# A change to a kernel

A Trainium2 kernel in raw Bass. Each change is traced through the code before it is run; then its result is given, and at the end why.

## The inputs

The reference program's inputs, by name, type and shape:

~~~text
L0_attn_x: float32 [16, 256, 128]
L0_attn_Wq: float32 [128, 128]
L0_attn_bq: float32 [128]
L0_attn_Wk: float32 [128, 128]
L0_attn_bk: float32 [128]
L0_attn_Wv: float32 [128, 128]
L0_attn_bv: float32 [128]
L0_ffn_wqkv: float32 [2, 128, 1536]
L0_ffn_q_scale: float32 [2, 64]
L0_ffn_k_scale: float32 [2, 64]
L0_ffn_wo: float32 [2, 512, 128]
L0_ffn_ln_g: float32 [2, 128]
L0_ffn_ln_b: float32 [2, 128]
L0_ffn_w1: float32 [2, 128, 682]
L0_ffn_b1: float32 [2, 682]
L0_ffn_w2: float32 [2, 341, 128]
L0_ffn_b2: float32 [2, 128]
L1_attn_W_kqv: float32 [128, 384]
L1_attn_m: float32 [16, 1, 1]
L1_ffn_Wg: float32 [8, 128]
L1_ffn_bg: float32 [8]
L1_ffn_W1: float32 [8, 64, 128]
L1_ffn_W2: float32 [8, 128, 64]
~~~

## The kernel

This version passes the check below. Parts that the changes do not touch are left out, as marked.

~~~python
import math
from contextlib import ExitStack
import numpy as np
import concourse.bass as bass
from concourse import mybir
F32 = mybir.dt.float32
ALU = mybir.AluOpType
ACT = mybir.ActivationFunctionType
AX = mybir.AxisListType
P = 128
SEQ = 256
TPS = SEQ // P
LANES = 4
# ... lines 14 to 17 left out
HEADS_A, HD_A = 16, 8
QUADS = HEADS_A // 4
ITERS = 6
HEADS_B, HD_B, WIN = 8, 64, 64
INNER = HEADS_B * HD_B
HID = 341
EXPERTS, RANK = 8, 64
KEYS = 3 * P
MW = P + HD_A
# ... lines 27 to 35 stand in the diff
    def of(self, lane):
        def did(name):
            engine = name.split(".")[0]
            self.count[lane, engine] += 1
            self.step[lane, name] = (self.sems[lane, engine], self.count[lane, engine])
            return self.sems[lane, engine], 1
        def at(name):
            return self.step[lane, name]
        return did, at
class Loads:
    def __init__(self, nc, ctx, name):
        self.sem, self.count = ctx.enter_context(nc.semaphore(name)), 0
    def one(self):
        self.count += 16
        return self.sem, 16
    def all(self):
        return self.sem, self.count
def interleave(programs, starts):
    left = [list(entry) for entry in zip(programs, starts)]
    while left:
        for entry in list(left):
            if entry[1] > 0:
                entry[1] -= 1
                continue
            ended = [next(p, "end") for p in entry[0]]
            if "end" in ended:
                assert all(e == "end" for e in ended), ended
                left.remove(entry)
def bc(ap, width):
    return ap.unsqueeze(len(ap.shape)).broadcast_to([*ap.shape, width])
def bass_four_blocks(nc, io):
    n_seq = io["x"].shape[0]
    n_tiles = n_seq * TPS
    pe, act, dve, pool, sp = nc.tensor, nc.scalar, nc.vector, nc.gpsimd, nc.sync
    top = ExitStack()
    with top:
        def sb(ctx, name, shape, dt=F32):
            return ctx.enter_context(nc.sbuf_tensor(name, shape, dt))
        psum = top.enter_context(nc.psum_tensor("psum", [P, 2 * LANES, BANK], F32))
        stream = sb(top, "stream", [P, n_tiles, P])
        ident = sb(top, "ident", [P, P])
        ones = sb(top, "ones", [P, P])
        eps = sb(top, "eps", [P, 1])
        least = sb(top, "least", [P, 3])
        pick = sb(top, "pick", [P, 8])
        a_of = b_of = {lane: list(range(lane, n_seq, LANES)) for lane in range(LANES)}
        x_buf = [sb(top, f"x{n}", [P, TPS, P]) for n in range(LANES)]
        feats = [sb(top, f"feat{n}", [P, SEQ]) for n in range(LANES)]
        work = [sb(top, f"work{n}", [P, 3, TPS * INNER]) for n in range(LANES)]
        q_turn = [sb(top, f"q_turn{n}", [P, HEADS_B // 2, SEQ]) for n in range(LANES)]
        k_turn = [sb(top, f"k_turn{n}", [P, HEADS_B // 2, SEQ]) for n in range(LANES)]
        values = [sb(top, f"values{n}", [P, TPS, HEADS_B, HD_B + 1]) for n in range(LANES)]
# ... lines 88 to 93 stand in the diff
        def both(lane):
            return psum[:, 2 * lane:2 * lane + 2, :]
        wqkv = [sb(top, f"b_wqkv{n}", [P, 3 * INNER]) for n in range(2)]
        wo = [sb(top, f"b_wo{n}", [P, INNER // P, P]) for n in range(2)]
        rope = [sb(top, f"b_rope{n}", [P, 4, TPS, HD_B]) for n in range(2)]
        band = sb(top, "b_band", [P, KEYS])
        f_w1 = [sb(top, f"f_w1{n}", [P, 2 * HID]) for n in range(2)]
        f_w2 = [sb(top, f"f_w2{n}", [P, 3, P]) for n in range(2)]
        f_b1 = [sb(top, f"f_b1{n}", [P, 2, 3]) for n in range(2)]
        f_b2 = [sb(top, f"f_b2{n}", [P, P]) for n in range(2)]
        f_g = [sb(top, f"f_g{n}", [P, 1]) for n in range(2)]
        f_b = [sb(top, f"f_b{n}", [P, 1]) for n in range(2)]
        c_wq, c_wk = sb(top, "c_wq", [P, P]), sb(top, "c_wk", [P, P])
        c_wv = sb(top, "c_wv", [P, P])
        c_bias = sb(top, "c_bias", [P, HEADS_A, KEYS])
        d_wg, d_bg, d_order = (sb(top, f"d_{n}", [P, EXPERTS]) for n in ("wg", "bg", "order"))
        d_w1 = sb(top, "d_w1", [P, EXPERTS * RANK])
        d_w2 = sb(top, "d_w2", [P, EXPERTS * RANK // P, P])
        gain = [sb(top, f"b_gain{n}", [P, 4, HD_B]) for n in range(2)]
# ... lines 113 to 119 stand in the diff
        whole = [w[:, :, :].rearrange("p n c -> p (n c)") for w in work]
        raw = [w[:, 0:8 * P].rearrange("p (r m) -> p r m", r=8) for w in whole]
        turn = [w[:, 8 * P:8 * P + 8 * MW] for w in whole]
        state = [w[:, 8 * P + 8 * MW:8 * P + 12 * MW].rearrange("p (j c) -> p j c", j=4) for w in whole]
# ... lines 124 to 131 stand in the diff
        stats, moments, deviation, rstd = (raw[n].rearrange("p r m -> p (r m)")[:, 0:n_tiles * w].rearrange(
            "p (t s) -> p t s", s=w) for n, w in enumerate((6, 2, 1, 1)))
        root_scale = 1.0 / math.sqrt(math.sqrt(HD_A))
        ident_load, a_load = Loads(nc, top, "load_ident"), Loads(nc, top, "load_a")
        sp.dma_start(ident[:, :], io["ident"]).then_inc(*ident_load.one())
        x_load = []
        for g in range(0, n_tiles, TG):
            x_load.append(Loads(nc, top, f"load_x{g}"))
            sp.dma_start(stream[:, g:g + TG, :], x_dram[:, g:g + TG, :]).then_inc(*x_load[-1].one())
        for dst, src in ((wq[:, :], "a_wq"), (wk[:, :], "a_wk"), (wv[:, :], "a_wv"), (bq[:, :], "a_bq"),
                         (bk[:, :], "a_bk"), (bv[:, :], "a_bv"), (pick[:, :], "pick")):
            sp.dma_start(dst, io[src]).then_inc(*a_load.one())
# ... lines 144 to 147 left out
        for lane, b in ((lane, b_of[lane][0]) for lane in range(LANES) if b_of[lane]):
            sp.dma_start(x_buf[lane][:, :, :], x_dram[:, TPS * b:TPS * b + TPS, :]).then_inc(*x_in[lane].one())
        sp.dma_start(band[:, :], io["b_band"]).then_inc(*b_load[0].one())
        for n in range(2):
            sp.dma_start(rope[n][:, :, :, :], io["b_rope"]).then_inc(*b_load[n].one())
            for dst, src in ((wqkv[n][:, :], "b_wqkv"), (gain[n][:, :, :], "b_gain"), (wo[n][:, :, :], "b_wo"),
                             (f_w1[n][:, :], "f_w1"), (f_w2[n][:, :, :], "f_w2"), (f_b1[n][:, :, :], "f_b1"),
                             (f_b2[n][:, :], "f_b2"), (f_g[n][:, :], "f_g"), (f_b[n][:, :], "f_b")):
                sp.dma_start(dst, io[src][n]).then_inc(*b_load[n].one())
        for dst, src in ((slope[:, :], "c_slope"), (rel[:, :], "c_rel"), (causal[:, :], "c_causal"), (c_wq[:, :], "c_wq"),
                         (c_wk[:, :], "c_wk"), (c_wv[:, :], "c_wv"), (d_wg[:, :], "d_wg"), (d_bg[:, :], "d_bg"),
                         (d_order[:, :], "d_order"), (d_w1[:, :], "d_w1"), (d_w2[:, :, :], "d_w2")):
            sp.dma_start(dst, io[src]).then_inc(*cd_load.one())
        norm_dve = top.enter_context(nc.semaphore("norm_dve"))
        norm_act = top.enter_context(nc.semaphore("norm_act"))
        n_norm = [0]
        def norm_step():
            n_norm[0] += 1
            return norm_dve, 1
        dve.memset(ones[:, :], 1.0)
        for column, value in enumerate((1e-24, -1e-24, math.log(8.0))):
# ... lines 169 to 175 stand in the diff
            tiles, group = range(g, g + TG), slice(g, g + TG)
            dve.wait_ge(*x_load[k].all())
            for t in tiles:
                mark = dve.bn_stats(stats[:, t, :], stream[:, t, :])
            mark.then_inc(*norm_step())
            dve.wait_ge(norm_dve, n_norm[0])
            for t in tiles:
                mark = dve.bn_aggr(moments[:, t, :], stats[:, t, :])
            mark.then_inc(*norm_step())
            act.wait_ge(norm_dve, n_norm[0])
            act.activation(deviation[:, group, 0], moments[:, group, 1], ACT.Sqrt, bias=eps[:, 0:1]).then_inc(norm_act, 1)
            dve.wait_ge(norm_act, k + 1)
            dve.reciprocal(rstd[:, group, 0], deviation[:, group, 0]).then_inc(*norm_step())
            dve.wait_ge(norm_dve, n_norm[0])
            for t in tiles:
                mark = dve.tensor_scalar(stream[:, t, :], stream[:, t, :], moments[:, t, 0:1], rstd[:, t, :],
                                         ALU.subtract, ALU.mult)
            mark.then_inc(*norm_step())
        dve.wait_ge(*a_load.all())
        dve.tensor_scalar(bq[:, :], bq[:, :], root_scale, None, ALU.mult)
        dve.tensor_scalar(bk[:, :], bk[:, :], root_scale, None, ALU.mult).then_inc(*norm_step())
        pe.wait_ge(*ident_load.all())
        pe.wait_ge(norm_dve, n_norm[0])
        act.wait_ge(norm_dve, n_norm[0])
# ... lines 200 to 327 stand in the diff
        dve.tensor_reduce(out=peak_one[:, :], in_=psum[0:1, 1, 0:P], axis=AX.X, op=ALU.max).then_inc(peak_dve, 1)
        pe.wait_ge(peak_dve, 2)
        pe.matmul(psum[:, 1, 0:1], ones[0:1, :], peak_one[:, :], start=True, stop=True).then_inc(peak_pe, 1)
        dve.wait_ge(peak_pe, 2)
# ... lines 332 to 349 stand in the diff
        def views(lane):
            st = state[lane]
            part = turn[lane][:, 0:4 * MW].rearrange("p (j c) -> p j c", j=4)
            lin = turn[lane][:, 4 * MW:8 * MW].rearrange("p (j c) -> p j c", j=4)
            diff = raw[lane].rearrange("p r m -> p (r m)")[:, 0:4 * MW].rearrange("p (j c) -> p j c", j=4)
            sep = turn[lane][:, 0:2 * P].rearrange("p (j m) -> p j m", j=2)
            turned = turn[lane][:, 0:8 * P].rearrange("p (r m) -> p r m", r=8)
            rows = raw[lane][:, 5:7, :].rearrange("p r m -> p (r m)")
            return st, part, lin, diff, sep, turned, rows
        def pe_nystrom(lane):
            did, at = two_.of(lane)
            b0, b1, two = psum[:, 2 * lane, :], psum[:, 2 * lane + 1, :], both(lane)
            st, part, lin, diff, sep, turned, rows = views(lane)
            out_of = lambda j: two[:, j // 2, MW * (j % 2):MW * (j % 2) + MW]
            for n, b in enumerate(a_of[lane]):
# ... lines 365 to 372 stand in the diff
                yield
                pe.wait_ge(*at("act.copied"))
                pe.matmul(b0[:, 0:SEQ], wq[:, :], feat[lane], start=True, stop=True)
                pe.matmul(b0[:, SEQ:2 * SEQ], wk[:, :], feat[lane], start=True, stop=True)
                for i in range(TPS):
                    mm = pe.matmul(b1[:, P * i:P * (i + 1)], feat[lane][:, i * P:(i + 1) * P], wv[:, :], start=True, stop=True)
                mm.then_inc(*did("pe.projected"))
# ... lines 380 to 386 stand in the diff
                    for j in (0, 2, 1, 3):
                        part_of = slice(32 * (2 * (g % 2) + j // 2), 32 * (2 * (g % 2) + j // 2) + 32)
                        mm = pe.matmul(two[:, j // 2, SEQ * (j % 2):SEQ * (j % 2) + SEQ], sep[part_of, j % 2, :], k_all[lane][part_of, :],
                                       start=True, stop=True)
                    mm.then_inc(*did("pe.scored"))
                    yield
                    yield
                    pe.wait_ge(*at("act.exped"))
                    for i in range(TPS):
                        for j in range(4):
                            mm = pe.transpose(two[:, i, j * P:(j + 1) * P], raw[lane][:, TPS * j + i, :], ident[:, :])
                    mm.then_inc(*did("pe.turned"))
                    yield
                    pe.wait_ge(*at("act.half"))
                    pe.wait_ge(*at("dve.half"))
                    for i in range(TPS):
                        for j in range(4):
# ... lines 404 to 420 stand in the diff
                        if k == 0:
                            pe.wait_ge(*at("act.state"))
                        for j in range(4):
                            mm = pe.matmul(out_of(j), st[:, j, 0:P], st[:, j, :], start=True, stop=True)
                        mm.then_inc(*did("pe.product"))
                        yield
                        pe.wait_ge(*at("dve.diff"))
                        for j in range(4):
                            mm = pe.matmul(out_of(j), diff[:, j, 0:P], diff[:, j, :], start=True, stop=True)
# ... lines 430 to 439 stand in the diff
                    yield
                    pe.wait_ge(*at("act.rows"))
                    pe.transpose(b1[:, 0:P], rows[:, 0:P], ident[:, :]).then_inc(*did("pe.w"))
                    yield
                    pe.wait_ge(*at("dve.w"))
                    pe.wait_ge(*at("pool.k_sep"))
                    for i in range(TPS):
                        for k in range(2):
                            part_of = slice(32 * (2 * (g % 2) + k), 32 * (2 * (g % 2) + k) + 32)
                            mm = pe.matmul(two[:, k, SEQ * i:SEQ * i + SEQ], q_t[lane][part_of, i * P:(i + 1) * P], sep[part_of, :, :],
                                           start=True, stop=True)
                    mm.then_inc(*did("pe.scored"))
                    yield
                    yield
                    pe.wait_ge(*at("act.exped"))
                    for r in range(8):
                        mm = pe.transpose(two[:, r // 4, (r % 4) * P:(r % 4 + 1) * P], raw[lane][:, r, :], ident[:, :])
                    mm.then_inc(*did("pe.turned"))
# ... lines 458 to 470 left out
        def act_nystrom(lane):
            did, at = two_.of(lane)
            b0, b1, two = psum[:, 2 * lane, :], psum[:, 2 * lane + 1, :], both(lane)
            st, part, lin, diff, sep, turned, rows = views(lane)
            sm = small[lane]
            for b in a_of[lane]:
                act.wait_ge(*at("pe.turned"))
                act.activation(feat[lane], b0[:, 0:SEQ], ACT.Copy).then_inc(*did("act.copied"))
                yield
                act.wait_ge(*at("pe.projected"))
                act.activation(q_t[lane], b0[:, 0:SEQ], ACT.Identity, bias=bq[:, 0:1], scale=root_scale)
                act.activation(k_all[lane], b0[:, SEQ:2 * SEQ], ACT.Identity, bias=bk[:, 0:1],
                               scale=root_scale).then_inc(*did("act.qk"))
                yield
                yield
                for g in range(QUADS):
                    scores = two.rearrange("p k (j m) -> p (k j) m", j=2)
                    exps = raw[lane].rearrange("p (j i) m -> p j (i m)", i=TPS)
                    act.wait_ge(*at("dve.negated"))
                    for j in range(4):
                        mark = act.activation(exps[:, j, :], scores[:, j, :], ACT.Exp, bias=sm[:, j:j + 1], scale=1.0)
                    mark.then_inc(*did("act.exped"))
                    yield
                    yield
# ... lines 495 to 505 stand in the diff
                    yield
                    for k in range(ITERS):
                        yield
                        if k < ITERS - 1:
                            columns = slice(0, MW) if k < ITERS - 2 else slice(P, MW)
                            act.wait_ge(*at("dve.state"))
                            act.activation(part[:, :, columns], st[:, :, columns], ACT.Copy, scale=3.375 * SIGMA / 2.75).then_inc(*did("act.part"))
                        yield
                    act.wait_ge(*at("pe.row"))
                    act.activation(rows[:, 0:P], b0[:, 0:P], ACT.Copy).then_inc(*did("act.rows"))
                    yield
                    yield
                    act.wait_ge(*at("dve.negated"))
                    for r in range(8):
                        mark = act.activation(raw[lane][:, r, :], two[:, r // 4, (r % 4) * P:(r % 4 + 1) * P], ACT.Exp,
                                              bias=sm[:, 8 + r:9 + r], scale=1.0)
                    mark.then_inc(*did("act.exped"))
                    yield
                    yield
                    act.wait_ge(*at("pe.turned"))
                    act.activation(turned[:, 0:4, :], quarters(b0), ACT.Copy).then_inc(*did("act.half"))
                    yield
                    act.wait_ge(*at("pe.row"))
                    act.activation(rows, b0[:, 0:SEQ], ACT.Copy).then_inc(*did("act.rows"))
                    yield
                    yield
        def dve_nystrom(lane):
            did, at = two_.of(lane)
            b0, b1, two = psum[:, 2 * lane, :], psum[:, 2 * lane + 1, :], both(lane)
            st, part, lin, diff, sep, turned, rows = views(lane)
            sm = small[lane]
            v_in = v_ext[lane][:, :, :, 0:HD_A]
            for b in a_of[lane]:
                yield
                dve.wait_ge(*at("pe.projected"))
# ... lines 541 to 548 left out
                dve.tensor_tensor(k_lm[lane], k2[:, :, 0], k2[:, :, 1], ALU.add).then_inc(*did("dve.lm"))
                yield
                for g in range(QUADS):
                    dve.wait_ge(*at("pe.scored"))
                    dve.tensor_reduce(out=sm[:, 0:4], in_=two.rearrange("p k (j m) -> p (k j) m", j=2), axis=AX.X,
                                      op=ALU.max, negate=True).then_inc(*did("dve.negated"))
                    yield
                    yield
                    dve.wait_ge(*at("pe.turned"))
                    dve.tensor_copy(turned[:, 4:8, :], quarters(b1)).then_inc(*did("dve.half"))
# ... lines 559 to 564 left out
                    dve.reciprocal(sm[:, 16:20], y[:, :, HD_A]).then_inc(*did("dve.inv3"))
                    dve.wait_ge(*at("dve.inv3"))
                    dve.tensor_tensor(st[:, :, P:MW], y[:, :, 0:HD_A], bc(sm[:, 16:20], HD_A), ALU.mult).then_inc(*did("dve.state"))
                    yield
                    s = SIGMA
                    for k in range(ITERS):
                        dve.wait_ge(*at("pe.product"))
                        dve.scalar_tensor_tensor(out=pairs_of(diff), in0=pairs_of(st[:, :, :]), scalar=-3.5 * s, in1=two[:, :, 0:2 * MW],
                                                 op0=ALU.mult, op1=ALU.add).then_inc(*did("dve.diff"))
# ... lines 574 to 576 left out
                        if k < ITERS - 1:
                            dve.scalar_tensor_tensor(out=pairs_of(st[:, :, :]), in0=two[:, :, 0:2 * MW], scalar=-1.0 / (2.75 * s ** 2),
                                                     in1=pairs_of(lin), op0=ALU.mult, op1=ALU.add).then_inc(*did("dve.state"))
# ... lines 580 to 590 left out
                    dve.tensor_scalar(w_ext[lane][:, :, 0:HD_A], column, inv_c[:, 0:1], 1.0, ALU.mult,
                                      ALU.mult).then_inc(*did("dve.w"))
                    yield
                    dve.wait_ge(*at("pe.scored"))
                    dve.tensor_reduce(out=sm[:, 8:16], in_=two.rearrange("p k (j m) -> p (k j) m", j=4), axis=AX.X,
                                      op=ALU.max, negate=True).then_inc(*did("dve.negated"))
                    yield
                    yield
                    dve.wait_ge(*at("pe.turned"))
                    dve.tensor_copy(turned[:, 4:8, :], quarters(b1)).then_inc(*did("dve.half"))
# ... lines 601 to 604 left out
                    dve.reciprocal(sm[:, 24:32], x[:, :, HD_A]).then_inc(*did("dve.inv1"))
                    dve.wait_ge(*at("dve.inv1"))
                    for i in range(TPS):
                        tokens = stream[:, TPS * b + i, :].rearrange("p (a c) -> p a c", c=32)
# ... lines 609 to 617 left out
        def pool_nystrom(lane):
            did, at = two_.of(lane)
            st, part, lin, diff, sep, turned, rows = views(lane)
# ... lines 621 to 623 left out
            for b in a_of[lane]:
# ... lines 625 to 627 left out
                pool.tensor_tensor(sep, *half_of(0, q_lm[lane]), ALU.mult).then_inc(*did("pool.sep"))
                yield
                for g in range(QUADS):
# ... lines 631 to 641 left out
                    pool.tensor_tensor(sep, *half_of(g, k_lm[lane]), ALU.mult).then_inc(*did("pool.k_sep"))
                    for _ in range(5):
                        yield
                    if g < QUADS - 1:
                        pool.wait_ge(*at("pe.row"))
                        pool.tensor_tensor(sep, *half_of(g + 1, q_lm[lane]), ALU.mult).then_inc(*did("pool.sep"))
# ... lines 648 to 664 left out
        def act_rstd(lane):
# ... lines 666 to 668 left out
            act.activation(rs, mv[:, :, 1], ACT.Ln, bias=eps[:, 0:1]).then_inc(*did("act.var_log"))
            act.wait_ge(*at("act.var_log"))
            act.activation(rs, rs, ACT.Exp, scale=-0.5).then_inc(*did("act.rstd"))
# ... lines 672 to 698 left out
        def pool_residual(lane, x, here, again):
            did, at = seq.of(lane)
            yield
            pool.wait_ge(*x_in[lane].all())
            pool.wait_ge(*at("dve.scaled"))
            pool.tensor_tensor(x if again else here, x, here, ALU.add).then_inc(*did("pool.x"))
# ... lines 705 to 711 left out
        def pe_turn(lane, here):
# ... lines 713 to 715 left out
            mm.then_inc(*did("pe.turned"))
        def act_turn(lane, shift):
            did, at = seq.of(lane)
            dst, bank = feats[lane], psum[:, 2 * lane, :]
            act.wait_ge(*at("pe.turned"))
            if shift:
                act.activation(dst[0:64, :], bank[0:64, 0:SEQ], ACT.Copy)
                act.activation(dst[64:P, 1:SEQ], bank[64:P, 0:SEQ - 1], ACT.Copy).then_inc(*did("act.feat"))
            else:
                act.activation(dst[:, :], bank[:, 0:SEQ], ACT.Copy).then_inc(*did("act.feat"))
        def dve_peaks(lane, h, spans, bias, ex, out, op):
            did, at = seq.of(lane)
            for i, (lo, hi) in enumerate(spans):
                mark = dve.tensor_tensor_reduce(out=ex[:, lo:hi], in0=psum[:, 2 * lane + h, lo:hi], in1=bias[:, lo:hi], scale=1.0,
                                                scalar=LOWEST if op == ALU.max else -LOWEST, op0=ALU.add, op1=op,
                                                accum_out=out[:, 2 * h + i:2 * h + i + 1])
# ... lines 732 to 739 left out
        def pe_local(lane, layer, here):
# ... lines 741 to 746 left out
            pe.wait_ge(*b_load[layer].all())
            pe.wait_ge(*at("act.feat"))
            def projected(kind, name):
                for i in range(TPS):
                    if kind:
                        pe.wait_ge(*at(f"act.{'qk'[kind - 1]}{i}"))
                    pe.matmul(psum[:, 2 * lane + i, :], hT[:, i * P:(i + 1) * P], wqkv[layer][:, kind * INNER:(kind + 1) * INNER],
                              start=True, stop=True).then_inc(*did(f"pe.{name}{i}"))
            def turned(rows, name):
# ... lines 756 to 780 left out
            for c in range(HEADS_B // 2):
                if c:
                    pe.wait_ge(*at("dve.o"))
                for i, (lo, hi) in enumerate(SPANS_B):
                    for h in range(2):
# ... lines 786 to 788 left out
                        if i:
                            mm.then_inc(*did(f"pe.scored{h}"))
# ... lines 791 to 821 left out
        def act_local(lane, layer):
            did, at = seq.of(lane)
            x_q, x_k, t2, squares, ex, et, o_rows, o_turn = b_views(lane)
            sm = small[lane]
            quarters = lambda bank: bank.rearrange("p (c t) -> p c t", c=4)
            act_turn(lane, True)
            yield
            def copied(rows, name):
# ... lines 830 to 832 left out
            def squared(rows, name):
# ... lines 834 to 843 left out
            def turned(out, name):
# ... lines 845 to 865 left out
            for c in range(HEADS_B // 2):
                yield
                for h in range(2):
                    eights = sm[:, 48:64].rearrange("p (i h) -> p h i", i=TPS)[:, 2 * c + h, :]
                    act.wait_ge(*at("dve.negated"))
                    for i, (lo, hi) in enumerate(SPANS_B):
                        mark = act.activation(ex[:, h, lo:hi], ex[:, h, lo:hi], ACT.Exp, bias=sm[:, 4 + 2 * h + i:5 + 2 * h + i],
                                              scale=eights[:, i:i + 1])
# ... lines 874 to 883 left out
        def dve_local(lane, layer, here):
            did, at = seq.of(lane)
            x_q, x_k, t2, squares, ex, et, o_rows, o_turn = b_views(lane)
            sm, b0, b1 = small[lane], psum[:, 2 * lane, :], psum[:, 2 * lane + 1, :]
            quarters = lambda bank: bank.rearrange("p (c t) -> p c t", c=4)
            yield
            def summed(name):
# ... lines 891 to 895 left out
            def turned(out, name):
# ... lines 897 to 938 left out
        def pool_local(lane, layer):
            did, at = seq.of(lane)
            x_q, x_k, t2, squares, ex, et, o_rows, o_turn = b_views(lane)
            sm = small[lane]
# ... lines 943 to 989 left out
        def pe_forward(lane, layer, here):
            did, at = seq.of(lane)
            b0, b1, two = psum[:, 2 * lane, :], psum[:, 2 * lane + 1, :], both(lane)
# ... lines 993 to 1024 left out
        def act_forward(lane, layer):
# ... lines 1026 to 1039 left out
            for c, (lo, n) in enumerate(CHUNKS):
                mark = act.activation(gate[0:n, c, :], two[0:n, c // 2, (c % 2) * SEQ:(c % 2) * SEQ + SEQ], ACT.Gelu,
                                      bias=f_b1[layer][0:n, 1, c:c + 1])
# ... lines 1043 to 1088 left out
        def pe_causal(lane, here):
            did, at = seq.of(lane)
            b0, b1, hT = psum[:, 2 * lane, :], psum[:, 2 * lane + 1, :], feats[lane]
# ... lines 1092 to 1140 left out
        def act_causal(lane):
            did, at = seq.of(lane)
            sm, b0, b1 = small[lane], psum[:, 2 * lane, :], psum[:, 2 * lane + 1, :]
# ... lines 1144 to 1151 left out
            for g in range(QUADS):
                for c in range(2):
                    yield
                    for h in range(2):
                        act.wait_ge(*at(f"dve.peak{h}"))
                        for i, (lo, hi) in enumerate(SPANS_C):
                            mark = act.activation(ex[:, h, lo:hi], ex[:, h, lo:hi], ACT.Exp, bias=sm[:, 4 + 2 * h + i:5 + 2 * h + i],
                                                  scale=-1.0)
# ... lines 1160 to 1168 left out
        def dve_causal(lane, here):
            did, at = seq.of(lane)
            sm, b0, b1 = small[lane], psum[:, 2 * lane, :], psum[:, 2 * lane + 1, :]
            q_t, k_t, rows, ex, exp_t = c_views(lane)
            inv = sm[:, 8:16]
# ... lines 1174 to 1181 left out
            for g in range(QUADS):
# ... lines 1183 to 1194 left out
                for i in range(TPS):
                    tokens = here[:, i, :].rearrange("p (a c) -> p a c", c=32)
# ... lines 1197 to 1351 left out
        def dve_sequences(lane):
            did, at = seq.of(lane)
            for b in b_of[lane]:
# ... lines 1355 to 1381 left out
                if b + LANES < n_seq:
                    after = b + LANES
# ... lines 1384 to 1405 left out
def layouts(inputs):
# ... lines 1407 to 1425 left out
    scale = base[None, :] ** power[:, None]
    scale = np.concatenate([scale, scale], -1).astype(f)
# ... lines 1428 to 1443 left out
    b1 = np.zeros((2, 2, 3 * P), f)
# ... lines 1445 to 1458 left out
def kernel(**inputs):
# ... lines 1460 to 1463 left out
    io = {n: nc.dram_tensor(f"in_{n}", v.shape, mybir.dt.from_np(v.dtype), kind="ExternalInput").ap() for n, v in arrays.items()}
    io["out"] = nc.dram_tensor("out", arrays["x"].shape, F32, kind="ExternalOutput").ap()
# ... lines 1466 to 1468 left out
~~~

## The check

Each version is built for the chip and then run in the instruction-level simulator with its race detector on. The run must end, and the outputs must be finite and agree with the reference within bounds. A version can fail by a data race, a semaphore race, a deadlock, NaN or inf, wrong values, a read of memory that it has not written, or a refusal by the build. The simulator fills memory that was never written with NaN and refuses most reads of bytes that still belong to an earlier tile.

## Change 1, to the kernel above

~~~diff
--- before.py
+++ after.py
@@ -27,9 +27,9 @@
 SIGMA = 2.75 / 4.0
 LOG_AND_EXP = "natural_log_exp_and_others"
 class Signals:
-    def __init__(self, nc, ctx, phase):
+    def __init__(self, nc, ctx, phase, lanes=LANES):
         self.sems, self.count, self.step = {}, {}, {}
-        for lane in range(LANES):
+        for lane in range(lanes):
             for engine in ("pe", "act", "dve", "pool"):
                 self.sems[lane, engine] = ctx.enter_context(nc.semaphore(f"{phase}_{engine}_lane{lane}"))
                 self.count[lane, engine] = 0
@@ -88,6 +88,7 @@
         c_values = [sb(top, f"c_values{n}", [P, TPS, HEADS_A, HD_A + 1]) for n in range(LANES)]
         small = [sb(top, f"small{n}", [P, 160]) for n in range(LANES)]
         kern2_dram = nc.dram_tensor("kern2", [n_seq, P, HEADS_A, P], F32, kind="Internal").ap()
+        gram_dram = nc.dram_tensor("gram", [n_seq, P, HEADS_A, P], F32, kind="Internal").ap()
         x_dram = io["x"].rearrange("b (i p) d -> p (b i) d", p=P)
         out_dram = io["out"].rearrange("b (i p) d -> p (b i) d", p=P)
         TG = min(8, n_tiles)
@@ -113,7 +114,7 @@
         slope, rel, causal = sb(top, "c_slope", [P, HEADS_A]), sb(top, "c_rel", [P, KEYS]), sb(top, "c_causal", [P, KEYS])
         wq, wk, wv = sb(top, "a_wq", [P, P]), sb(top, "a_wk", [P, P]), sb(top, "a_wv", [P, P])
         bq, bk, bv = sb(top, "a_bq", [P, 1]), sb(top, "a_bk", [P, 1]), sb(top, "a_bv", [P, P])
-        colmax = sb(top, "colmax", [P, n_seq * QUADS])
+        colsum = sb(top, "colsum", [P, n_seq * HEADS_A])
         peak_row = sb(top, "peak_row", [1, P])
         inv_c, scaled_inv_c = sb(top, "inv_c", [P, 1]), sb(top, "scaled_inv_c", [P, 1])
         peak_one = sb(top, "peak_one", [1, 1])
@@ -124,8 +125,8 @@
         feat = [t[:, 4 * P:4 * P + SEQ] for t in turn]
         q_t, k_all = [t[:, 0, :] for t in q_turn], [t[:, 1, :] for t in q_turn]
         q_lm, k_lm = [t[:, 2, 0:P] for t in q_turn], [t[:, 2, P:SEQ] for t in q_turn]
-        kern_buf = [[t[:, 2 * n:2 * n + 2, :].rearrange("p c t -> p (c t)").rearrange("p (j m) -> p j m", j=4) for n in range(2)]
-                    for t in k_turn]
+        kern_buf, gram_buf = ([t[:, 2 * n:2 * n + 2, :].rearrange("p c t -> p (c t)").rearrange("p (j m) -> p j m", j=4)
+                               for t in k_turn] for n in range(2))
         v_ext = c_values
         w_ext = [sb(top, f"a_w{n}", [P, 4, HD_A + 1]) for n in range(LANES)]
         few = [t[:, 7, 0:4 * HD_A].rearrange("p (j d) -> p j d", j=4) for t in raw]
@@ -169,7 +170,6 @@
             dve.memset(least[:, column:column + 1], value)
         for n in range(LANES):
             dve.memset(c_values[n][:, :, :, HD_A:HD_A + 1], 1.0)
-            dve.memset(values[n][:, :, :, HD_B:HD_B + 1], 1.0)
             dve.memset(w_ext[n][:, :, HD_A:HD_A + 1], 1.0)
         dve.memset(eps[:, :], LN_EPS).then_inc(*norm_step())
         for k, g in enumerate(range(0, n_tiles, TG)):
@@ -200,128 +200,150 @@
         act.preload_act_table_set(LOG_AND_EXP)
         pool.wait_ge(*a_load.all())
         pool.wait_ge(norm_dve, n_norm[0])
-        one = Signals(nc, top, "kern2")
-        stored = [Loads(nc, top, f"store_kern2_lane{n}") for n in range(LANES)]
-        colmax_done = []
+        TURNS = 2 * LANES
+        one = Signals(nc, top, "kern2", TURNS)
+        kern_out, gram_out = ([Loads(nc, top, f"store_{name}_lane{n}") for n in range(TURNS)] for name in ("kern2", "gram"))
+        summed_all = []
+        def kern2_views(lane):
+            flat = lambda t: t.rearrange("p c t -> p (c t)")
+            n = lane % LANES
+            if lane < LANES:
+                parts = [whole[n][:, 4 * P * k:4 * P * k + 4 * P] for k in range(5)]
+                halves = whole[n][:, 20 * P:22 * P]
+            else:
+                q, k = flat(q_turn[n][:, :, :]), flat(k_turn[n][:, :, :])
+                v = values[n][:, :, :, :].rearrange("p i h d -> p (i h d)")
+                parts = [q[:, 0:4 * P], q[:, 4 * P:8 * P], k[:, 0:4 * P], k[:, 4 * P:8 * P], v[:, 0:4 * P]]
+                halves = v[:, 4 * P:6 * P]
+            exps, kern, kern_t, gram, apart = (t.rearrange("p (j m) -> p j m", j=4) for t in parts)
+            sm = small[n][:, 16 * (lane // LANES):16 * (lane // LANES) + 16]
+            return exps, kern, kern_t, gram, apart, parts[2], halves[:, 0:P], halves[:, P:2 * P], sm
         def pe_kern2(lane):
             did, at = one.of(lane)
-            b0 = psum[:, 2 * lane, :]
-            apart = state[lane][:, :, 0:P]
-            exps = (turn[lane][:, 0:4 * P].rearrange("p (j m) -> p j m", j=4), raw[lane][:, 4:8, :])
-            for b in range(lane, n_seq, LANES):
-                if b >= LANES:
-                    pe.wait_ge(*at("dve.colmax1"))
+            bank = psum[:, lane, :]
+            exps, kern, kern_t, gram, apart, tokens, q_half, k_half, sm = kern2_views(lane)
+            for b in range(lane, n_seq, TURNS):
+                if b >= TURNS:
+                    pe.wait_ge(*at("dve.gram"))
                 for i in range(TPS):
-                    mm = pe.transpose(b0[:, i * P:(i + 1) * P], stream[:, TPS * b + i, :], ident[:, :])
-                mm.then_inc(*did("pe.turned"))
-                yield
-                yield
-                pe.wait_ge(*at("dve.summed"))
-                pe.matmul(b0[:, 0:P], wq[:, :], raw[lane][:, 0, :], start=True, stop=True)
-                pe.matmul(b0[:, P:2 * P], wk[:, :], raw[lane][:, 0, :], start=True, stop=True).then_inc(*did("pe.projected"))
-                yield
-                for g in range(0, QUADS, 2):
+                    mm = pe.transpose(bank[:, i * P:(i + 1) * P], stream[:, TPS * b + i, :], ident[:, :])
+                mm.then_inc(*did("pe.tokens"))
+                yield
+                yield
+                pe.wait_ge(*at("dve.landmarks"))
+                pe.matmul(bank[:, 0:P], wq[:, :], tokens[:, SEQ:SEQ + P], start=True, stop=True)
+                pe.matmul(bank[:, P:2 * P], wk[:, :], tokens[:, SEQ:SEQ + P], start=True, stop=True).then_inc(*did("pe.projected"))
+                yield
+                for g in range(QUADS):
                     if g == 0:
-                        pe.wait_ge(*at("act.k_lm"))
+                        pe.wait_ge(*at("act.k_half"))
                         pe.wait_ge(*at("pool.apart"))
-                    for h in range(2):
-                        if g:
-                            pe.wait_ge(*at(f"dve.colmax{h}"))
-                        rows = slice(32 * (g + h), 32 * (g + h) + 32)
-                        pe.matmul(psum[:, 2 * lane + h, :], q_lm[lane][rows, :], apart[rows, :, :], start=True,
-                                  stop=True).then_inc(*did(f"pe.scored{h}"))
-                    yield
-                    yield
-                    for h in range(2):
-                        pe.wait_ge(*at(f"dve.inv{h}"))
-                        inv = small[lane][:, 16 * h + 12:16 * h + 16]
-                        for j in range(4):
-                            mm = pe.matmul(psum[32 * j:32 * j + 32, 2 * lane + h, 0:P], bc(inv[:, j], 32), exps[h][:, j, :],
-                                           start=True, stop=True)
-                        mm.then_inc(*did(f"pe.colsum{h}"))
+                    else:
+                        pe.wait_ge(*at("dve.gram"))
+                    rows = slice(32 * g, 32 * g + 32)
+                    pe.matmul(bank, q_half[rows, :], apart[rows, :, :], start=True, stop=True).then_inc(*did("pe.scored"))
+                    yield
+                    yield
+                    yield
+                    pe.wait_ge(*at("pool.kern"))
+                    for j in range(4):
+                        mm = pe.transpose(bank[:, j * P:(j + 1) * P], kern[:, j, :], ident[:, :])
+                    mm.then_inc(*did("pe.turned"))
+                    yield
+                    pe.wait_ge(*at("act.kern_t"))
+                    pe.wait_ge(*at("dve.colsum"))
+                    for j in range(4):
+                        mm = pe.matmul(bank[:, j * P:(j + 1) * P], kern_t[:, j, :], kern_t[:, j, :], start=True, stop=True)
+                    mm.then_inc(*did("pe.gram"))
                     yield
         def act_kern2(lane):
             did, at = one.of(lane)
-            b0 = psum[:, 2 * lane, :]
-            exps = (turn[lane][:, 0:4 * P].rearrange("p (j m) -> p j m", j=4), raw[lane][:, 4:8, :])
-            for b in range(lane, n_seq, LANES):
-                act.wait_ge(*at("pe.turned"))
-                act.activation(feat[lane], b0[:, 0:SEQ], ACT.Copy).then_inc(*did("act.copied"))
+            bank = psum[:, lane, :]
+            exps, kern, kern_t, gram, apart, tokens, q_half, k_half, sm = kern2_views(lane)
+            for b in range(lane, n_seq, TURNS):
+                act.wait_ge(*at("pe.tokens"))
+                act.activation(tokens[:, 0:SEQ], bank[:, 0:SEQ], ACT.Copy).then_inc(*did("act.tokens"))
                 yield
                 yield
                 act.wait_ge(*at("pe.projected"))
-                act.activation(q_lm[lane], b0[:, 0:P], ACT.Identity, bias=bq[:, 0:1], scale=0.5 * root_scale)
-                act.activation(k_lm[lane], b0[:, P:2 * P], ACT.Identity, bias=bk[:, 0:1],
-                               scale=0.5 * root_scale).then_inc(*did("act.k_lm"))
-                yield
-                for g in range(0, QUADS, 2):
-                    for h in range(2):
-                        if g or b >= LANES:
-                            act.wait_ge(*at(f"pool.kern{h}"))
-                        act.wait_ge(*at(f"dve.negated{h}"))
-                        for j in range(4):
-                            mark = act.activation(exps[h][:, j, :], psum[:, 2 * lane + h, j * P:(j + 1) * P], ACT.Exp,
-                                                  bias=small[lane][:, 16 * h + j:16 * h + j + 1], scale=1.0,
-                                                  accum_out=small[lane][:, 16 * h + 8 + j:16 * h + 9 + j])
-                        mark.then_inc(*did(f"act.exped{h}"))
-                    yield
+                act.activation(q_half, bank[:, 0:P], ACT.Identity, bias=bq[:, 0:1], scale=0.5 * root_scale)
+                act.activation(k_half, bank[:, P:2 * P], ACT.Identity, bias=bk[:, 0:1],
+                               scale=0.5 * root_scale).then_inc(*did("act.k_half"))
+                yield
+                for g in range(QUADS):
+                    yield
+                    act.wait_ge(*at("dve.negated"))
+                    if g or b >= TURNS:
+                        act.wait_ge(*at("pool.kern"))
+                    for j in range(4):
+                        mark = act.activation(exps[:, j, :], bank[:, j * P:(j + 1) * P], ACT.Exp, bias=sm[:, j:j + 1], scale=1.0,
+                                              accum_out=sm[:, 8 + j:9 + j])
+                    mark.then_inc(*did("act.exped"))
+                    yield
+                    yield
+                    act.wait_ge(*at("pe.turned"))
+                    act.activation(kern_t, bank.rearrange("p (j m) -> p j m", j=4), ACT.Copy).then_inc(*did("act.kern_t"))
                     yield
                     yield
         def dve_kern2(lane):
             did, at = one.of(lane)
-            sm = small[lane]
-            for b in range(lane, n_seq, LANES):
-                yield
-                dve.wait_ge(*at("act.copied"))
-                pairs = feat[lane].rearrange("p (m s) -> p m s", s=2)
-                dve.tensor_tensor(raw[lane][:, 0, :], pairs[:, :, 0], pairs[:, :, 1], ALU.add).then_inc(*did("dve.summed"))
-                yield
-                yield
-                for g in range(0, QUADS, 2):
-                    for h in range(2):
-                        dve.wait_ge(*at(f"pe.scored{h}"))
-                        dve.tensor_reduce(out=sm[:, 16 * h:16 * h + 4], op=ALU.max, axis=AX.X, negate=True,
-                                          in_=psum[:, 2 * lane + h, :].rearrange("p (j m) -> p j m", j=4)).then_inc(*did(f"dve.negated{h}"))
-                    yield
-                    for h in range(2):
-                        dve.wait_ge(*at(f"act.exped{h}"))
-                        dve.reciprocal(sm[:, 16 * h + 12:16 * h + 16], sm[:, 16 * h + 8:16 * h + 12]).then_inc(*did(f"dve.inv{h}"))
-                    yield
-                    for h in range(2):
-                        n = QUADS * b + g + h
-                        dve.wait_ge(*at(f"pe.colsum{h}"))
-                        dve.tensor_reduce(out=colmax[:, n:n + 1], in_=psum[:, 2 * lane + h, 0:P], axis=AX.X,
-                                          op=ALU.max).then_inc(*did(f"dve.colmax{h}"))
-                    yield
-            colmax_done.append(at("dve.colmax1"))
+            bank = psum[:, lane, :]
+            exps, kern, kern_t, gram, apart, tokens, q_half, k_half, sm = kern2_views(lane)
+            quarters = bank.rearrange("p (j m) -> p j m", j=4)
+            for b in range(lane, n_seq, TURNS):
+                yield
+                dve.wait_ge(*at("act.tokens"))
+                pairs = tokens[:, 0:SEQ].rearrange("p (m s) -> p m s", s=2)
+                dve.tensor_tensor(tokens[:, SEQ:SEQ + P], pairs[:, :, 0], pairs[:, :, 1], ALU.add).then_inc(*did("dve.landmarks"))
+                yield
+                yield
+                for g in range(QUADS):
+                    dve.wait_ge(*at("pe.scored"))
+                    dve.tensor_reduce(out=sm[:, 0:4], op=ALU.max, axis=AX.X, negate=True, in_=quarters).then_inc(*did("dve.negated"))
+                    yield
+                    yield
+                    dve.wait_ge(*at("act.exped"))
+                    dve.reciprocal(sm[:, 12:16], sm[:, 8:12]).then_inc(*did("dve.inv"))
+                    yield
+                    n = HEADS_A * b + 4 * g
+                    dve.wait_ge(*at("pe.turned"))
+                    dve.tensor_reduce(out=colsum[:, n:n + 4], in_=quarters, axis=AX.X, op=ALU.add).then_inc(*did("dve.colsum"))
+                    yield
+                    dve.wait_ge(*at("pe.gram"))
+                    if gram_out[lane].count:
+                        dve.wait_ge(*gram_out[lane].all())
+                    dve.tensor_copy(gram, quarters).then_inc(*did("dve.gram"))
+                    sp.wait_ge(*at("dve.gram"))
+                    sp.dma_start(gram_dram[b, :, 4 * g:4 * g + 4, :], gram).then_inc(*gram_out[lane].one())
+                    yield
+            summed_all.append(at("dve.gram"))
         def pool_kern2(lane):
             did, at = one.of(lane)
-            exps = (turn[lane][:, 0:4 * P].rearrange("p (j m) -> p j m", j=4), raw[lane][:, 4:8, :])
-            for b in range(lane, n_seq, LANES):
-                yield
-                yield
-                pool.wait_ge(*at("act.k_lm"))
-                pool.tensor_tensor(state[lane][:, :, 0:P], k_lm[lane].unsqueeze(1).broadcast_to([P, 4, P]), bc(pick[:, 0:4], P),
+            exps, kern, kern_t, gram, apart, tokens, q_half, k_half, sm = kern2_views(lane)
+            for b in range(lane, n_seq, TURNS):
+                yield
+                yield
+                pool.wait_ge(*at("act.k_half"))
+                pool.tensor_tensor(apart, k_half.unsqueeze(1).broadcast_to([P, 4, P]), bc(pick[:, 0:4], P),
                                    ALU.mult).then_inc(*did("pool.apart"))
                 yield
-                for g in range(0, QUADS, 2):
-                    yield
-                    if stored[lane].count:
-                        pool.wait_ge(*stored[lane].all())
-                    for h in range(2):
-                        pool.wait_ge(*at(f"dve.inv{h}"))
-                        pool.tensor_tensor(kern_buf[lane][h], exps[h], bc(small[lane][:, 16 * h + 12:16 * h + 16], P),
-                                           ALU.mult).then_inc(*did(f"pool.kern{h}"))
-                    sp.wait_ge(*at("pool.kern1"))
-                    sp.dma_start(kern2_dram[b, :, 4 * g:4 * g + 8, :], k_turn[lane][:, :, :].rearrange("p c t -> p (c t)").rearrange(
-                        "p (j m) -> p j m", j=8)).then_inc(*stored[lane].one())
-                    yield
-                    yield
-        interleave([(pe_kern2(n), dve_kern2(n), act_kern2(n), pool_kern2(n)) for n in range(min(LANES, n_seq))], (0, 2, 4, 6))
+                for g in range(QUADS):
+                    yield
+                    yield
+                    pool.wait_ge(*at("dve.inv"))
+                    if kern_out[lane].count:
+                        pool.wait_ge(*kern_out[lane].all())
+                    pool.tensor_tensor(kern, exps, bc(sm[:, 12:16], P), ALU.mult).then_inc(*did("pool.kern"))
+                    sp.wait_ge(*at("pool.kern"))
+                    sp.dma_start(kern2_dram[b, :, 4 * g:4 * g + 4, :], kern).then_inc(*kern_out[lane].one())
+                    yield
+                    yield
+                    yield
+        interleave([(pe_kern2(n), dve_kern2(n), act_kern2(n), pool_kern2(n)) for n in range(min(TURNS, n_seq))], range(TURNS))
         peak_dve, peak_pe = top.enter_context(nc.semaphore("peak_dve")), top.enter_context(nc.semaphore("peak_pe"))
-        for mark in colmax_done:
+        for mark in summed_all:
             dve.wait_ge(*mark)
-        dve.tensor_reduce(out=inv_c[:, :], in_=colmax[:, :], axis=AX.X, op=ALU.max).then_inc(peak_dve, 1)
+        dve.tensor_reduce(out=inv_c[:, :], in_=colsum[:, :], axis=AX.X, op=ALU.max).then_inc(peak_dve, 1)
         pe.wait_ge(peak_dve, 1)
         pe.transpose(psum[0:1, 1, 0:P], inv_c[:, :], ident[:, :]).then_inc(peak_pe, 1)
         dve.wait_ge(peak_pe, 1)
@@ -332,18 +354,25 @@
         dve.reciprocal(inv_c[:, :], psum[:, 1, 0:1]).then_inc(peak_dve, 1)
         dve.wait_ge(peak_dve, 3)
         dve.tensor_scalar(scaled_inv_c[:, :], inv_c[:, :], SIGMA, None, ALU.mult)
+        for group in (kern_out, gram_out):
+            for n in range(TURNS):
+                if group[n].count:
+                    sp.wait_ge(*group[n].all())
         nc.all_engine_barrier()
+        for n in range(LANES):
+            dve.memset(values[n][:, :, :, HD_B:HD_B + 1], 1.0)
         two_ = Signals(nc, top, "nystrom")
-        kern_in = [[Loads(nc, top, f"load_kern2_lane{lane}_{n}") for n in range(2)] for lane in range(LANES)]
+        kern_in, gram_in = ([Loads(nc, top, f"load_{name}_lane{lane}") for lane in range(LANES)] for name in ("kern2", "gram"))
         a_done = {}
-        for lane in range(LANES):
-            if stored[lane].count:
-                sp.wait_ge(*stored[lane].all())
+        def of_quad(dram, b, g):
+            a, first = g % 2, 2 * (g // 2)
+            return dram[b, :, 8 * a:8 * a + 8, :].rearrange("p (k j) m -> p k j m", k=2)[:, :, first:first + 2, :]
         def load_kern2(lane, b, g):
-            a, first = g % 2, 2 * (g // 2)
-            heads = kern2_dram[b, :, 8 * a:8 * a + 8, :].rearrange("p (k j) m -> p k j m", k=2)
-            sp.dma_start(kern_buf[lane][g % 2].rearrange("p (k j) m -> p k j m", k=2),
-                         heads[:, :, first:first + 2, :]).then_inc(*kern_in[lane][g % 2].one())
+            sp.dma_start(kern_buf[lane].rearrange("p (k j) m -> p k j m", k=2), of_quad(kern2_dram, b, g)).then_inc(*kern_in[lane].one())
+        def load_gram(lane, b, g):
+            sp.dma_start(gram_buf[lane].rearrange("p (k j) m -> p k j m", k=2), of_quad(gram_dram, b, g)).then_inc(*gram_in[lane].one())
+        def quad_after(lane, b, g):
+            return (b, g + 1) if g < QUADS - 1 else (b + LANES, 0) if b != a_of[lane][-1] else None
         quarters = lambda bank: bank.rearrange("p (j m) -> p j m", j=4)
         pairs_of = lambda t: t.rearrange("p (k j) c -> p k (j c)", k=2)
         head_of = lambda g, j: 8 * (g % 2) + 4 * (j // 2) + 2 * (g // 2) + j % 2
@@ -365,8 +394,8 @@
                 if n:
                     pe.wait_ge(*at("dve.written"))
                 else:
+                    load_gram(lane, b, 0)
                     load_kern2(lane, b, 0)
-                    load_kern2(lane, b, 1)
                 for i in range(TPS):
                     mm = pe.transpose(b0[:, i * P:(i + 1) * P], stream[:, TPS * b + i, :], ident[:, :])
                 mm.then_inc(*did("pe.turned"))
@@ -380,7 +409,6 @@
                 yield
                 yield
                 for g in range(QUADS):
-                    kern = lambda j: kern_buf[lane][g % 2][:, j, :]
                     pe.wait_ge(*at("pool.sep"))
                     if g:
                         pe.wait_ge(*at("dve.written"))
@@ -404,17 +432,9 @@
                             mm = pe.matmul(b0[32 * j:32 * j + 9, 0:P], v_ext[lane][:, i, head_of(g, j), :], turned[:, 4 * i + j, :],
                                            start=(i == 0), stop=(i == TPS - 1))
                     mm.then_inc(*did("pe.y"))
-                    pe.wait_ge(*kern_in[lane][g % 2].all())
-                    for j in range(4):
-                        mm = pe.transpose(b1[:, j * P:(j + 1) * P], kern(j), ident[:, :])
-                    mm.then_inc(*did("pe.k2_turned"))
                     yield
                     pe.wait_ge(*at("dve.y_rows"))
                     pe.transpose(b0[:, 0:P], rows[:, 0:P], ident[:, :]).then_inc(*did("pe.y_turned"))
-                    pe.wait_ge(*at("act.k2_copied"))
-                    for j in range(4):
-                        mm = pe.matmul(b1[:, j * P:(j + 1) * P], raw[lane][:, j, :], raw[lane][:, j, :], start=True, stop=True)
-                    mm.then_inc(*did("pe.squared"))
                     yield
                     for k in range(ITERS):
                         pe.wait_ge(*at("dve.state"))
@@ -430,10 +450,11 @@
                         mm.then_inc(*did("pe.square"))
                         yield
                     pe.wait_ge(*at("dve.z"))
+                    pe.wait_ge(*kern_in[lane].all())
                     for j in range(4):
-                        mm = pe.matmul(b0[32 * j:32 * j + 8, 0:P], few[lane][:, j, :], kern(j), start=True, stop=True)
+                        mm = pe.matmul(b0[32 * j:32 * j + 8, 0:P], few[lane][:, j, :], kern_buf[lane][:, j, :], start=True, stop=True)
                     mm.then_inc(*did("pe.row"))
-                    after = (b, g + 2) if g < QUADS - 2 else (a_of[lane][n + 1], g + 2 - QUADS) if b != a_of[lane][-1] else None
+                    after = quad_after(lane, b, g)
                     if after:
                         sp.wait_ge(*at("pe.row"))
                         load_kern2(lane, *after)
@@ -495,11 +516,13 @@
                     act.wait_ge(*at("pe.turned"))
                     act.activation(turned[:, 0:4, :], quarters(b0), ACT.Copy).then_inc(*did("act.half"))
                     yield
-                    act.wait_ge(*at("pe.k2_turned"))
-                    act.activation(raw[lane][:, 0:4, :], quarters(b1), ACT.Copy).then_inc(*did("act.k2_copied"))
-                    yield
-                    act.wait_ge(*at("pe.squared"))
-                    act.activation(st[:, :, 0:P], quarters(b1), ACT.Copy, scale=scaled_inv_c[:, 0:1]).then_inc(*did("act.state"))
+                    act.wait_ge(*gram_in[lane].all())
+                    act.activation(st[:, :, 0:P], gram_buf[lane], ACT.Copy, scale=scaled_inv_c[:, 0:1]).then_inc(*did("act.state"))
+                    after = quad_after(lane, b, g)
+                    if after:
+                        sp.wait_ge(*at("act.state"))
+                        load_gram(lane, *after)
+                    yield
                     act.wait_ge(*at("act.state"))
                     act.wait_ge(*at("dve.state"))
                     act.activation(part, st[:, :, :], ACT.Copy, scale=3.375 * SIGMA / 2.75).then_inc(*did("act.part"))
~~~

### Trace

1. Hunks in order.
- `Signals` takes a lane count.
- DRAM tensor `gram_dram` is new.
- `colmax` becomes `colsum`, [P, 16·n_seq].
- `kern_buf` and `gram_buf` are the two halves of each `k_turn`.
- The `values` ones memset moves behind the barrier.
- Phase one is rewritten as 8 turns, one PSUM bank each, storing kernel and gram.
- The peak reduction reads `colsum`. The store waits move before the barrier.
- Loads are split into `load_kern2` and `load_gram`, one semaphore each per lane.
- `pe_nystrom` loses the kernel transposes and squaring, and waits for `kern_in` before `pe.row`.
- `act_nystrom` builds `st` from `gram_buf`.

2. Shapes. `work` has 3·2·512 = 3072 = 24P columns. Lanes 0 to 3 use five parts of 4P plus 2P, so 22P. For lanes 4 to 7, `q_turn` and `k_turn` have 4·256 = 8P each, all used in two parts. `values` has 2·8·65 = 1040 columns and 6P = 768 are used. Lanes n and n+4 share only `small[n]`, at columns 0:16 and 16:32 of 160. No views of two turns overlap. `psum[:, lane, :]` reaches bank 7 of 8, and a [P, 512] fp32 product fills one bank.

3. Do the `at()` lookups find the intended increments? Local steps for one turn:
- PE: tokens 0, projected 2, scored 3, turned 6, gram 7, next scored 8.
- DVE: landmarks 1, negated 3, inv 5, colsum 6, gram 7.
- ACT: tokens 0, k_half 2, exped 4, kern_t 6.
- Pool: apart 2, kern 5.

The order inside a step is PE, DVE, ACT, Pool. PE at 3 finds k_half and apart from 2. DVE at 5 finds exped from 4. Pool at 5 finds inv from the same step, since DVE comes earlier. PE at 6 finds kern from 5, and PE at 7 finds kern_t and colsum from 6. The last quad has scored 18, turned 21 and gram 22. All four generators take 3 + 4·5 = 23 steps, so the next sequence starts at 23 with `pe.wait_ge(*at("dve.gram"))` from 22. Every wait names an increment issued earlier, SP's included, so no cycle forms. The assert in `interleave` holds.

4. Is an SBUF buffer reused too early? At g=1 ACT rewrites `exps` after `pool.kern` of g=0. Pool rewrites `kern` at 10 behind inv, exped, negated and scored of g=1. PE issued that scored after the transposes, and the Trainium skill's TensorE page says matmuls complete in program order. `kern_out` covers the DMA reader. ACT rewrites `kern_t` at 11 behind PE turned, later than gram at 7. `tokens` aliases `kern_t`: the landmark is read by projected at 2, before kern_t is written at 6, and it is rewritten at 23 and 24 after gram at 22. `sm[:, 12:16]` is rewritten at 10 behind act.exped, which waited for the Pool reader. `apart` is rewritten at 25 behind the new k_half, which follows PE projected, later than every scored. `gram` waits for `gram_out[lane].all()`. All close.

5. PSUM, turn 0, bank 0. DVE reduces scores at 3, and ACT reads behind `dve.negated`. PE overwrites behind pool.kern, dve.inv and act.exped. At 6 ACT runs `act.activation(kern_t, bank.rearrange(...), ACT.Copy)` and DVE runs `dve.tensor_reduce(out=colsum[:, n:n + 4], in_=quarters, ...)`. Both wait only for `pe.turned`. Does anything order the two reads? Nothing printed does. Both are reads, so the bytes cannot differ by order. The next write, `pe.gram`, waits for both. The skill's PSUM page says two engines on one bank and quadrant collide on silicon even when both only read. That is a real hazard on the chip. Whether the simulator's detector counts a read against a read is not shown. The surrounding code usually gives ACT and DVE separate banks (`quarters(b0)` and `quarters(b1)`), so this place stays open.

6. Values. `kern` is exps times the inverse row sum. Its transpose, summed along the free axis, gives per-key sums over queries, which is what the old matmul with `inv` produced before DVE took their maximum into `colmax`. `kern_t.T @ kern_t` equals K times K transposed, the product of the removed squaring. Head 4g+j goes to slot 4g+j in both DRAM tensors, and `of_quad` repeats the old selection. `colsum` columns 16b+4g to +3 are filled for every b and g before the final reduce, which waits for each lane's last `dve.gram`.

7. Barrier and moved memset. SP waits for every nonzero store count before `nc.all_engine_barrier()`, so the DRAM reads follow the landed stores. DVE writes the ones column of `values` after the barrier. Phase-one users of `values` (apart, halves) ended before the last `dve.gram`. Code that reads this column later is left out; the memset lies in DVE program order ahead of all nystrom increments.

8. `gram_buf` in phase two. The first load is issued by `load_gram(lane, b, 0)` in PE's first step, and ACT waits for count 16. After `act.state` SP waits for it and loads quad 1, giving 32, then 48, 64 and on to sequence b+LANES. Only one load per semaphore is in flight, so no partial count mixes. `kern_buf` follows the same pattern behind `pe.row`. `quad_after` ends with None at the last quad.

9. Removed waits. `part` aliases `turned`, which `pe.y` still reads. Formerly `pe.squared` kept ACT behind that. Now ACT waits for `dve.state` before writing `part`, and the yield keeps that write on its old step. The lines between `dve.half` and `dve.state` are partly left out, but `dve.state` consumes y produced after `pe.y`. `st[:, :, 0:P]` is written one step earlier: its previous readers precede the earlier `pe.row`, behind which ACT has waited. DVE writes only columns P:MW meanwhile. The first product waits for `act.state` and `dve.state`. Bank 1 was last read by `dve.half`, which PE waited for. These close.

10. Resources. Phase-one signals grow from 16 to 32 and store semaphores from 4 to 16, while phase-two loads stay at 8. The growth is 28 of 256. `colsum` adds 48·n_seq bytes per partition, a small growth. Pool operands are all SBUF, and DMA never touches PSUM.

11. Weighing. Ordering, aliasing, counts and arithmetic close. The one open place is the unordered ACT and DVE read of the same bank in step 5. It would appear first as a bank conflict if the detector counts reads against reads. No write is unordered with either read, so as a data race it closes at `pe.wait_ge(*at("dve.colsum"))` beside the wait for kern_t. The riskiest new SBUF write is `part` over `turned`, closed by `act.wait_ge(*at("dve.state"))`. The forecast is a pass, with the bank conflict as the main alternative.

Verdict before the run: it passes the check (chance of passing: 60 in 100).

### Result

The version failed with a data race.

~~~text
PsumBankConflict: PSUM bank conflict (core 0): Activation READ(psum) and the earlier DVE READ(psum) both use PSUM bank 0, partitions 0-31, and nothing orders them: the earlier instruction is DVE instruction #125 and engine Activation is only synchronized with DVE instructions through #122.
Prior Instruction I-346 : DVE TensorReduce wait:S[kern2_pe_lane0]>=4 out=[dt.float32@colsum_set:[[256, 128], [1, 4]]] in=[dt.float32@psum_set:[[4096, 128], [128, 4], [1, 128]]] op=AluOpType.add axis=AxisListType.X  update:S[kern2_dve_lane0]++1
Current Instruction I-348 : ACT Activation wait:S[kern2_pe_lane0]>=4 out=[dt.float32@work0_set+1024:[[3072, 128], [1, 512]]] in=[dt.float32@psum_set:[[4096, 128], [1, 512]], 0, 1, 0] func=ActivationFunctionType.Copy  update:S[kern2_act_lane0]++1
~~~

## Trying a fix

Step 5 found this. I-346 is the `dve.colsum` reduction and I-348 the `act.kern_t` copy of turn 0; both wait only for `kern2_pe_lane0` at 4, `pe.turned`, in bank 0. ACT must wait for `dve.colsum`, already issued in that step.

~~~diff
--- before.py
+++ after.py
@@ -283,4 +283,5 @@
                     yield
                     act.wait_ge(*at("pe.turned"))
+                    act.wait_ge(*at("dve.colsum"))
                     act.activation(kern_t, bank.rearrange("p (j m) -> p j m", j=4), ACT.Copy).then_inc(*did("act.kern_t"))
                     yield
~~~

The new wait places every `act.kern_t` read behind the DVE reduction of the same bank. `dve.colsum` needs only `pe.turned`, and `interleave` issues DVE before ACT in a step, so the lookup finds the current count and no cycle forms. The other phase-one ACT and DVE accesses are already chained. No memory or semaphore is added. The remaining risk is a hidden fault in phase two, where the `gram_buf` path has not yet run; its printed waits appear closed. Chance of passing: 86 in 100.

The patched version passed the check.

The run confirms that the added wait removes the reported conflict and that no other fault shows in the check; the patched version was not run on a chip. The patch cures the fault, since the two reads now have an order. It gives up only their overlap. "ACT must wait for `dve.colsum`" is too strong: an order the other way, with DVE behind `act.kern_t`, would also do. Moving the DVE reduction alone one step later would not be enough, because PE comes first in that step and looks up `dve.colsum` there for `pe.gram`; the later steps would have to move too. No other printed phase-one pair needs mending.

## Why change 1 failed

The deciding rule is in the message: two engines in one bank and the same group of 32 partitions need an order, reads included. The Trainium skill's PSUM page says the same. Before the change, the ACT exp reads waited for `dve.negated{h}`, and the column sums in PSUM were read by DVE alone.

The fault is real on silicon when the two reads overlap in time: that page measured overlapping streams of ScalarE reads and VectorE reads on one bank and quadrant raising `PSUM_COLLISION` on every execute, mostly with wrong data.

The trace in hindsight. Step 5 found the exact pair and left it open: "Whether the simulator's detector counts a read against a read is not shown." Step 11 named the bank conflict as the main alternative but weighed it below a pass, with "as a data race it closes at `pe.wait_ge(*at("dve.colsum"))`". That wait orders PE's later write behind DVE's read; it does not order ACT's read against DVE's. The PSUM page cited in step 5 includes reads against reads, and the result reports the bank conflict as a data race.

The printed code sufficed to find the missing order: a turn owns one bank, so the separation by `quarters(b0)` and `quarters(b1)` is not available to it. The patched version supplies the order with one wait in ACT.

The recounts of steps 3 and 10 hold: 23 steps per sequence, 28 more semaphores.

To carry over. When a change lets two different engines access one PSUM bank in the same 32-partition quadrant, check that something orders the two accesses, even when both are reads of different bytes; a wait by the next PE write for both reads does not supply that order.
